# A change to a kernel

A Trainium2 kernel in raw Bass. Each change is traced through the code before it is run; then its result is given, and at the end why.

## The inputs

From the reference program:

~~~python
kernel_name = 'mk_adj_ffn_d1_adj_r2_5cd2df'
~~~

The reference program's inputs, by name, type and shape:

~~~text
x: float32 [8, 1024, 128]
adj: int32 [1024, 1024]
L0_gnn_Wq: float32 [128, 128]
L0_gnn_bq: float32 [128]
L0_gnn_Wk: float32 [128, 128]
L0_gnn_bk: float32 [128]
L0_gnn_Wv: float32 [128, 128]
L0_gnn_bv: float32 [128]
L0_gnn_Wo: float32 [128, 128]
L0_gnn_bo: float32 [128]
L0_gnn_gamma: float32 [128]
L0_gnn_beta: float32 [128]
L0_ffn_Wg: float32 [128, 8]
L0_ffn_bg: float32 [8]
L0_ffn_W1: float32 [8, 128, 256]
L0_ffn_b1: float32 [8, 256]
L0_ffn_W2: float32 [8, 256, 128]
L0_ffn_b2: float32 [8, 128]
~~~

## The kernel

This version passes the check below. Parts that the changes do not touch are left out, as marked.

~~~python
import collections
from contextlib import ExitStack
import numpy as np
import concourse.bass as bass
from concourse import mybir
F32 = mybir.dt.float32
BF16 = mybir.dt.bfloat16
I32 = mybir.dt.int32
U32 = mybir.dt.uint32
ALU = mybir.AluOpType
ACT = mybir.ActivationFunctionType
AXIS = mybir.AxisListType
P = 128
BATCH, SEQ, D = 8, 1024, 128
HEADS, DH = 4, 32
EXPERTS, HIDDEN = 8, 256
BLOCK = 512
TILES = BLOCK // P
TOKENS = BATCH * SEQ
BLOCKS = TOKENS // BLOCK
CHUNKS = SEQ // P
STEPS = BLOCKS * CHUNKS
SQUARES = BLOCK // DH
LN_EPS = 1e-5
SCORE_SCALE = 1.0 / float(np.sqrt(DH))
CLIP = 10.0 * float(np.sqrt(DH))
LAG = 2
E_RING = 3
PARTS = 12
PAIRS = [(a, b) for a in range(EXPERTS) for b in range(a + 1, EXPERTS)]
NP = len(PAIRS)
ROOM = TOKENS // P + 1
SPARE = NP * ROOM
ROW = 260
ID_AT = 2 * D
NOWHERE = 1 << 20
FFN_TILES = (TOKENS + NP * (P - 1)) // P
WAY_IN = HIDDEN + 2
WIDE = WAY_IN + HIDDEN
XT_RING, XN_RING, W_RING, H_RING, O_RING = 9, 3, 3, 3, 6
COPIED_ACT = 12
def sure(v):
    return (v + 1) * TILES - NP * (P - 1) // P
GROUPS = [(12, 0, sure(12)), (14, sure(12), sure(14)), (15, sure(14), FFN_TILES)]
REST = len(GROUPS) - 1
GROUP_OF = {at: g for g, (_, at, _) in enumerate(GROUPS)}
MASKED_AT = GROUPS[REST][1]
LONGEST = max(end - at for _, at, end in GROUPS)
SLOTS = FFN_TILES + 2
SPREAD = [0, 1, 4, 9, 15, 22, 32, 34]
SPAN = SPREAD[-1] + 1
LOWEST = -3.0e38
def code_of(a, b):
    return float(SPREAD[a] + SPREAD[b])
def need(eng, sem, value):
    if value > 0:
        eng.wait_ge(sem, value)
LATE = BLOCKS - 2
def is_block(u):
    return 0 <= u < BLOCKS
def done(u):
    return min(max(u + 1, 0), BLOCKS)
def graph_transformer_layer(nc, x, adjT, wqT, bq, wkT, bk, wvT, bv, woT, bo, gamma, beta,
                            wg, bg, w1, b1T, w2, b2, out):
    ctx = ExitStack()
    with ctx:
        def sb(name, shape, dt=F32):
            return ctx.enter_context(nc.sbuf_tensor(name, shape, dt))
        def sem(name):
            return ctx.enter_context(nc.semaphore(name))
        def sems(name, n):
            return [sem(f"{name}_{k}") for k in range(n)]
        def bank(name, shape):
            return ctx.enter_context(nc.psum_tensor(name, shape, F32))
        x_blocks = x.rearrange("b n d -> (b n) d").rearrange("(v t p) d -> v p t d", t=TILES, p=P)
        out_rows = out.rearrange("b n d -> (b n) d")
        sorted_tiles = nc.dram_tensor("sorted_rows", (SPARE + 1, P, ROW), F32).ap()
        sorted_rows = sorted_tiles.rearrange("a p d -> (a p) d")
        ident = sb("ident", [P, P])
        tri = sb("tri", [P, P], BF16)
        all_ones = sb("all_ones", [P, P], BF16)
# ... lines 82 to 91 left out
        W_Q, W_K, W_V, W_O = range(4)
# ... lines 93 to 105 left out
        b2_rep = sb("b2_rep", [P, EXPERTS, D])
        near = sb("near", [P, 6 * SEQ])
        near_u = near[:].bitcast(U32)
        x_in, xn = (near[:, k * SEQ:(k + 1) * SEQ].rearrange("p (a t d) -> p a t d", a=2, t=TILES) for k in (3, 4))
        xnT = near[:, 5 * SEQ:6 * SEQ].rearrange("p (a n) -> p a n", a=2)
        xnT_bo = sb("xnT_bo", [P, 4, BLOCK])
        q_last, k_last = sb("q_last", [P, BLOCK]), sb("k_last", [P, SEQ])
        v_last = sb("v_last", [P, CHUNKS, D])
        qT = [q_last[:], near[:, 0:BLOCK], near[:, BLOCK:2 * BLOCK]]
        kT = [near[:, SEQ:2 * SEQ], k_last[:]]
        v_sb = [near[:, 2 * SEQ:3 * SEQ].rearrange("p (c d) -> p c d", d=D), v_last[:]]
        e = sb("e", [P, E_RING, HEADS, BLOCK])
        ctx_part = sb("ctx_part", [P, PARTS, SQUARES, DH])
# ... lines 119 to 134 left out
        NG = len(GROUPS)
# ... lines 136 to 161 left out
        owner = sb("owner", [NP, NG, LONGEST])
        table = sb("table", [1, FFN_TILES, 4], I32)
        ln = {}
        both = {name: sb(f"ln13_{name}", [P, 2 * TILES, size])
                for name, size in (("mv", 3), ("minus", 1), ("var", 1), ("rstd", 1), ("shift", 1))}
        for n in ("1", "2", "3"):
            if n == "2":
                of = {name: sb(f"ln2_{name}", [P, TILES, size])
                      for name, size in (("mv", 3), ("minus", 1), ("var", 1), ("rstd", 1), ("shift", 1))}
            else:
                at = int(n) // 3 * TILES
                of = {name: both[name][:, at:at + TILES, :] for name in both}
            ln[n] = dict(stats=sb(f"ln{n}_stats", [P, TILES, 6]), **of,
                         s_stats=sem(f"ln{n}_stats_ready"), s_mv=sem(f"ln{n}_mv_ready"),
                         s_minus=sem(f"ln{n}_minus_ready"), s_var=sem(f"ln{n}_var_ready"),
                         s_rstd=sem(f"ln{n}_rstd_ready"), s_shift=sem(f"ln{n}_shift_ready"),
                         s_out=sem(f"ln{n}_out_ready"), name=n)
        scores_ps = bank("scores_ps", [P, HEADS, BLOCK])
        ctx_ps = bank("ctx_ps", [P, BLOCK])
        z_ps = bank("z_ps", [P, BLOCK])
        job_ps = [bank(f"job_ps{k}", [P, BLOCK]) for k in range(2)]
        def turned_x2_ps(v):
            return job_ps[1] if v < LATE - 2 else job_ps[0]
        def rank_ps(v):
            return job_ps[0] if v in (12, 14) else job_ps[1]
        def turned_ps(v):
            return job_ps[1] if v == 1 else job_ps[0]
        def k_ps(v):
            return job_ps[1] if v <= 1 else job_ps[0]
        def v_ps(v):
            return job_ps[1] if v == 1 else job_ps[0]
        def q_ps(v):
            return (ctx_ps, job_ps[1], job_ps[0])[min(v, 2)]
        table_ps = [job_ps[0]] + [job_ps[1]] * (len(GROUPS) - 1)
        twice_ps = table_ps[REST][:, 2 * P:2 * P + GROUPS[REST][2] - GROUPS[REST][1]]
        experts, part_flat = bound_mem[:, 0, :], bound_mem[:, 1, :]
        B2_SPAN = (EXPERTS - 1) * WIDE + D
        b2_pair = sb("b2_pair", [P, B2_SPAN])
        xt_at = [6 * SEQ + (k - XT_RING) * ROW for k in range(XT_RING)]
        e_flat = e[:].rearrange("p a b c -> p (a b c)")
        xT_at = [k * P for k in range(XN_RING)]
        hid_at = [xT_at[-1] + P + k * 4 * P for k in range(H_RING)]
        o_at = [hid_at[-1] + 4 * P + k * D for k in range(O_RING)]
        wc_at = [k * 2 * WAY_IN for k in range(W_RING)]
        x2b_at = [W_RING * 2 * WAY_IN + k * D for k in range(2)]
        x_loaded = sems("x_loaded", 2)
        post_loaded = sems("post_loaded", 2)
# ... lines 209 to 267 left out
        table_filled, table_ready = sem("table_filled"), sem("table_ready")
        xt_loaded = sems("xt_loaded", XT_RING)
        xt_filled = sem("xt_filled")
        xt_turned = sem("xt_turned")
        w_copied, w_copied_act = sem("w_copied"), sem("w_copied_act")
        hidden_pre = sem("hidden_pre")
        hidden_ready = sem("hidden_ready")
        y_ready = sem("y_ready")
        x2b_ready = sem("x2b_ready")
        o_ready = sem("o_ready")
        out_stored = sems("out_stored", XT_RING)
        both_minus, both_rstd = sem("both_minus_ready"), sem("both_rstd_ready")
        HALF0_D = CHUNKS // 2
        block = ctx.enter_context(nc.Block())
        @block.sync
        def _(sp):
            def row(ap, n, parts=P):
                return ap.rearrange("(a n) -> a n", a=1).to_broadcast([parts, n])
            def column(ap):
                return ap.rearrange("(p a) -> p a", a=1)
            def load_x(v):
                need(sp, ln["1"]["s_out"], v - 1)
                sp.dma_start(x_in[:, v % 2], x_blocks[v]).then_inc(x_loaded[v % 2], 16)
# ... lines 291 to 311 left out
            def load_post(v):
                need(sp, x2_ready, v - 1)
                sp.dma_start(x_post[:, v % 2], x_blocks[v]).then_inc(post_loaded[v % 2], 16)
# ... lines 315 to 332 left out
            sp.wait_ge(q_filled, BLOCKS)
            for i in range(FFN_TILES):
                if i in GROUP_OF:
                    g = GROUP_OF[i]
                    sp.wait_ge(table_ready, g + 1)
                    for k in range(3):
                        sp.wait_ge(scattered[k], 16 * TILES * len(range(k, GROUPS[g][0] + 1, 3)))
                if i == XT_RING:
                    load_post(BLOCKS - 1)
                at = sp.value_load(table[0:1, i, 0:1], min_val=0, max_val=SPARE * P)
                r = i % XT_RING
                need(sp, out_stored[r], 16 * (i // XT_RING))
                sp.dma_start(near[:, xt_at[r]:xt_at[r] + ROW], sorted_rows[bass.ds(at, P), :])\
                    .then_inc(xt_loaded[r], 16)
            for r in range(XT_RING):
                sp.wait_ge(out_stored[r], 16 * len(range(r, FFN_TILES, XT_RING)))
        @block.tensor
        def _(pe):
            def scores(s):
# ... lines 352 to 357 left out
                for h in range(HEADS):
                    rows_of = slice(DH * h, DH * (h + 1))
                    ins = pe.matmul(scores_ps[:, h, :], kT[u // 2 % 2][rows_of, j * P:(j + 1) * P],
                                    qT[u % 3][rows_of, :], start=True, stop=True)
                ins.then_inc(score_ready, 1)
            def context(s):
# ... lines 364 to 368 left out
                for h in range(HEADS):
                    rows_of = slice(DH * h, DH * (h + 1))
                    ins = pe.matmul(ctx_ps[rows_of, :], v_sb[u // 2 % 2][:, j, rows_of], e[:, s % E_RING, h, :],
                                    start=True, stop=True)
                ins.then_inc(ctx_ready, 1)
                if j == 0:
                    need(pe, z_turned, u)
                for h in range(HEADS):
                    rows_of = slice(DH * h, DH * (h + 1))
                    ins = pe.matmul(z_ps[rows_of, :], one_column[:, j, :], e[:, s % E_RING, h, :],
                                    start=j == 0, stop=j == CHUNKS - 1, skip_group_check=True)
                ins.then_inc(z_added, 1)
            def turn_xn(v):
                pe.wait_ge(ln["1"]["s_out"], v + 1)
                need(pe, one_hot_ready, done(v - 5))
                if v == 1:
                    pe.wait_ge(k_ready, 1)
                if v == 2:
                    pe.wait_ge(v_ready, 1)
                for t in range(TILES):
                    ins = pe.transpose(turned_ps(v)[:, t * P:(t + 1) * P], xn[:, v % 2, t, :], ident[:])
                ins.then_inc(xnT_filled, 1)
            def keys(v):
                if v == 0:
                    pe.wait_ge(xnT_ready, 1)
                    pe.wait_ge(bias_ready, 1)
                else:
                    pe.wait_ge(xnT_bo_ready, v + 1)
                pe.matmul(k_ps(v)[:], w_proj[:, W_K, :], xnT[:, v % 2, :], start=True, stop=True)\
                    .then_inc(k_filled, 1)
            def values(v):
                pe.wait_ge(k_ready, v + 1)
                if v == 0:
                    pe.wait_ge(xnT_bo_ready, 1)
                for t in range(TILES):
                    cols = slice(t * P, (t + 1) * P)
                    ins = pe.matmul(v_ps(v)[:, cols], xnT[:, v % 2, cols], w_proj[:, W_V, :], start=True, stop=True)
                ins.then_inc(v_filled, 1)
            def queries(v):
                need(pe, v_ready, v + 1 if v else 0)
                pe.matmul(q_ps(v)[:], w_proj[:, W_Q, :], xnT[:, v % 2, :], start=True, stop=True)\
                    .then_inc(q_filled, 1)
            def turn_xn2(v):
# ... lines 412 to 418 left out
                for t in range(TILES):
                    ins = pe.transpose(turned_x2_ps(v)[:, t * P:(t + 1) * P], x_rows[:, v % 3, t, 0:D], ident[:])
                ins.then_inc(xn2T_filled, 1)
            def gate(v):
                pe.wait_ge(xn2T_ready, v + 1)
                need(pe, q_ready, done(v + 4))
                if v == 0:
                    pe.wait_ge(gates_spread, 1)
                for t in range(TILES):
                    ins = pe.matmul(job_ps[0][:, t * SPAN:(t + 1) * SPAN], xn2T[:, t * P:(t + 1) * P], wg_sb[:],
                                    start=True, stop=True)
                ins.then_inc(gate_filled, 1)
            def rank(v):
                pe.wait_ge(one_hot_ready, v + 1)
                if v == 15:
                    pe.wait_ge(table_ready, 2)
                if rank_ps(v) is job_ps[1]:
                    need(pe, ln["2"]["s_out"], done(v if v == 13 else v + 1))
                to = rank_ps(v)[:, 0:(TILES + 1) * NP].rearrange("p (t n) -> p t n", n=NP)
                pe.matmul(to[:, 0:TILES, :], tri[:], one_hot[:], start=True, stop=False, skip_group_check=True)
                pe.matmul(to[:, TILES, :], all_ones[:], one_hot[:, TILES - 1, :], start=False, stop=False,
                          skip_group_check=True)
                for t in range(TILES - 1):
                    pe.matmul(to[:, t + 1:TILES + 1, :], all_ones[:],
                              one_hot[:, t:t + 1, :].to_broadcast([P, TILES - t, NP]),
                              start=False, stop=False, skip_group_check=True)
                if v == 0:
                    pe.wait_ge(ranks_begun, 1)
                before = first_rank[0:1] if v == 0 else totals[:, (v - 1) % 2]
                pe.matmul(to[:], one_row[:], before.to_broadcast([1, TILES + 1, NP]), start=False, stop=True,
                          skip_group_check=True).then_inc(rank_filled, 1)
            def project(v, tiles=range(TILES)):
                pe.wait_ge(ctxT_ready, v + 1)
                need(pe, ranks_ready, done(v - 1 if v == 14 else v - 2))
                if v <= LATE - 2:
                    need(pe, xn2T_ready, v)
                if v == 15:
                    pe.wait_ge(ln["2"]["s_out"], 15)
                pe.wait_ge(xnT_bo_ready, v + 1)
                for t in tiles:
                    cols = slice(t * P, (t + 1) * P)
                    pe.transpose(job_ps[1][:, cols], xnT_bo[:, v % 4, cols], ident[:])
                    ins = pe.matmul(job_ps[1][:, cols], ctxT[:, cols], w_proj[:, W_O, :], start=False, stop=True,
                                    skip_group_check=True)
                if TILES - 1 in tiles:
                    ins.then_inc(proj_filled, 1)
# ... lines 465 to 476 left out
                ins.then_inc(n_col_filled, 1)
            def ends(g):
                pe.wait_ge(t_col_ready, g + 1)
                pe.matmul(table_ps[g][0:NP, 8:9], tri_pairs[:], t_col[:, g:g + 1], start=True, stop=True)\
                    .then_inc(end_filled, 1)
            def lookup(g):
                n = GROUPS[g][2] - GROUPS[g][1]
                pe.wait_ge(owner_ready, g + 1)
                pe.wait_ge(row_of_ready, g + 1)
                to = table_ps[g][0:1, 16:16 + 4 * n].rearrange("a (k i) -> a k i", k=4)
                if g == REST:
                    pe.wait_ge(twice_own_ready, 1)
                    pe.matmul(twice_ps, all_ones[0:NP, :], twice_own[:, 0:n], start=True, stop=True)
                pe.matmul(to[:, 0, :], one_column[0:NP, 0, 0:1], row_of[:, g, 0:n], start=True, stop=True)
                for k in range(3):
                    ins = pe.matmul(to[:, 1 + k, :], offsets[:, k:k + 1], owner[:, g, 0:n], start=True, stop=True)
                ins.then_inc(table_filled, 1)
            def turn_tile(i):
                r = i % XT_RING
                pe.wait_ge(xt_loaded[r], 16 * (i // XT_RING + 1))
                need(pe, xt_turned, i - 1)
                if i == 0:
                    pe.wait_ge(clipped, STEPS)
                pe.transpose(scores_ps[:, 2 + i % 2, 0:P], near[:, xt_at[r]:xt_at[r] + D], ident[:])\
                    .then_inc(xt_filled, 1)
            def first_product(i):
                pe.wait_ge(xt_turned, i + 1)
                need(pe, hidden_ready, 4 * (i - 1))
                xT = e_flat[:, xT_at[i % XN_RING]:xT_at[i % XN_RING] + P]
                for k in range(4):
                    if k % 2 == 0:
                        if i < COPIED_ACT:
                            pe.wait_ge(w_copied_act, 2 * i + 1 + k // 2)
                        else:
                            pe.wait_ge(w_copied, 2 * (i - COPIED_ACT) + 1 + k // 2)
                    at = wc_at[i % W_RING] + k // 2 * WAY_IN + k % 2 * P
                    ins = pe.matmul(scores_ps[:, i % 2, k * P:(k + 1) * P], part_flat[:, at:at + P], xT,
                                    start=True, stop=True)
                ins.then_inc(hidden_pre, 1)
            ways_out = {}
            def load_ways_out(i):
                if i in GROUP_OF:
                    pe.wait_ge(table_ready, GROUP_OF[i] + 1)
                if i == 0:
                    pe.wait_ge(experts_loaded, 16 * 4)
                _, ways_out[i] = nc.values_load_multi_w_load_instructions(
                    table[0:1, i, 1:3], engines=(mybir.EngineType.PE,), min_val=0, max_val=(EXPERTS - 1) * WIDE,
                    skip_runtime_bounds_check_because="a tile has one pair or none, and these are its constants")
            def second_product(i):
                to = (ctx_ps, z_ps)[i % 2][:, 0:D]
                need(pe, o_ready, i - 1)
                if i == 0:
                    pe.wait_ge(ctx_turned, STEPS)
                if i == 1:
                    pe.wait_ge(z_turned, BLOCKS)
                for k in range(4):
                    pe.wait_ge(hidden_ready, 4 * i + k + 1)
                    h_at = hid_at[i % H_RING] + k * P
                    w_out = experts[:, WAY_IN + k % 2 * D:WAY_IN + k % 2 * D + (EXPERTS - 1) * WIDE + D]
                    ins = pe.matmul(to, e_flat[:, h_at:h_at + P], w_out[:, bass.ds(ways_out[i][k // 2], D)],
                                    start=k == 0, stop=k == 3)
                ins.then_inc(y_ready, 1)
            pe.wait_ge(ident_ready, 1)
            pe.wait_ge(proj_loaded, 16 * 8)
            pe.matmul(job_ps[1][:, 0:1], w_proj[:, W_O, :], bv_sb[:], start=True, stop=True).then_inc(bias_filled, 1)
            turn_xn(0)
            keys(0)
            queries(0)
            for u in range(BLOCKS):
                for j in range(CHUNKS):
                    s = u * CHUNKS + j
# ... lines 548 to 597 left out
            for k in range(SLOTS):
                if k < FFN_TILES:
                    turn_tile(k)
                if k < LAG:
# ... lines 602 to 606 left out
                if k == 12:
                    project(15)
                if k == 13:
                    rank(14)
                if k == 16:
                    columns(1)
                if k == 18:
                    ends(1)
                if k == 20:
                    turn_xn2(15)
                if k == 21:
                    lookup(1)
                if k == 23:
                    rank(15)
                if k == 24:
                    columns(2)
                if k == 26:
                    ends(2)
                if k == 29:
                    lookup(2)
                if k >= 2:
                    load_ways_out(k - 2)
                if 1 <= k <= FFN_TILES:
                    first_product(k - 1)
                if k == 2:
                    rank(13)
                if k == 11:
                    gate(14)
                if k == 21:
                    gate(15)
                if k >= 2:
                    second_product(k - 2)
                if k == 2:
                    project(14)
        @block.scalar
        def _(act):
            def exponentials(s):
                act.wait_ge(clipped, s + 1)
                every = e[:, s % E_RING]
                nc.scalar.activation(every, every, ACT.Exp, scale=SCORE_SCALE).then_inc(exp_done, 1)
            def normalise(l, v, dst, src):
                act.wait_ge(l["s_shift"], v + 1)
                for t in range(TILES):
                    ins = nc.scalar.activation(dst[:, t, :], src[:, t, :], ACT.Identity, bias=l["shift"][:, t, :],
                                               scale=l["rstd"][:, t, :])
                ins.then_inc(l["s_out"], 1)
            def normalise_x(v):
                need(act, xnT_filled, v - 1)
                normalise(ln["1"], v, xn[:, v % 2], x_in[:, v % 2])
            def normalise_proj(v):
                need(act, x2_ready, v)
                normalise(ln["2"], v, n2, job_ps[1][:].rearrange("p (t d) -> p t d", d=D))
            def normalise_x2(v):
                normalise(ln["3"], v, x_rows[:, v % 3, :, 0:D], x_rows[:, v % 3, :, D:2 * D])
            def drain_xnT(v):
                act.wait_ge(xnT_filled, v + 1)
                nc.scalar.activation(xnT[:, v % 2, :], turned_ps(v)[:], ACT.Copy).then_inc(xnT_ready, 1)
                need(act, proj_filled, done(v - 4))
                if v == 0:
                    act.wait_ge(bias_ready, 1)
                nc.scalar.activation(xnT_bo[:, v % 4, :], turned_ps(v)[:], ACT.Identity, bias=bo_all[:, 0:1])\
                    .then_inc(xnT_bo_ready, 1)
            def drain_k(v):
                act.wait_ge(k_filled, v + 1)
                need(act, clipped, CHUNKS * 2 * (v // 2 - 1))
                nc.scalar.activation(kT[v // 2 % 2][:, v % 2 * BLOCK:(v % 2 + 1) * BLOCK], k_ps(v)[:], ACT.Identity,
                                     bias=bk_sb[:, 0:1]).then_inc(k_ready, 1)
            def drain_v(v):
                act.wait_ge(v_filled, v + 1)
                need(act, ctx_ready, CHUNKS * 2 * (v // 2 - 1))
                nc.scalar.activation(v_sb[v // 2 % 2][:, v % 2 * TILES:(v % 2 + 1) * TILES, :],
                                     v_ps(v)[:].rearrange("p (t d) -> p t d", d=D), ACT.Copy).then_inc(v_ready, 1)
            def drain_q(v):
                act.wait_ge(q_filled, v + 1)
                need(act, clipped, CHUNKS * (v - 2))
                nc.scalar.activation(qT[v % 3], q_ps(v)[:], ACT.Identity, bias=bq_sb[:, 0:1])\
                    .then_inc(q_ready, 1)
            def drain_xn2T(v):
                act.wait_ge(xn2T_filled, v + 1)
                need(act, gate_filled, v)
                nc.scalar.activation(xn2T[:], turned_x2_ps(v)[:], ACT.Copy).then_inc(xn2T_ready, 1)
            def drain_turned(i):
                act.wait_ge(xt_filled, i + 1)
                need(act, hidden_pre, i - XN_RING + 1)
                at = xT_at[i % XN_RING]
                nc.scalar.activation(e_flat[:, at:at + P], scores_ps[:, 2 + i % 2, 0:P], ACT.Copy)\
                    .then_inc(xt_turned, 1)
            ways_in = {}
            def load_ways_in(i):
                if i in GROUP_OF:
                    act.wait_ge(table_ready, GROUP_OF[i] + 1)
                _, ways_in[i] = nc.values_load_multi_w_load_instructions(
                    table[0:1, i, 1:3], engines=(mybir.EngineType.Activation,), min_val=0,
                    max_val=(EXPERTS - 1) * WIDE,
                    skip_runtime_bounds_check_because="a tile has one pair or none, and these are its constants")
            def copy_weights(i):
                if i == 0:
                    act.wait_ge(clipped, STEPS)
                    act.wait_ge(experts_loaded, 16 * 4)
                need(act, y_ready, i - W_RING + 1)
                for k in range(2):
                    at = wc_at[i % W_RING] + k * WAY_IN
                    nc.scalar.activation(part_flat[:, at:at + WAY_IN], experts[:, bass.ds(ways_in[i][k], WAY_IN)],
                                         ACT.Copy).then_inc(w_copied_act, 1)
            def gelus(i):
                need(act, y_ready, i - H_RING + 1)
                act.wait_ge(hidden_pre, i + 1)
                for k in range(4):
                    bias_at = wc_at[i % W_RING] + k // 2 * WAY_IN + HIDDEN + k % 2
                    h_at = hid_at[i % H_RING] + k * P
                    nc.scalar.activation(e_flat[:, h_at:h_at + P], scores_ps[:, i % 2, k * P:(k + 1) * P], ACT.Gelu,
                                         bias=part_flat[:, bias_at:bias_at + 1]).then_inc(hidden_ready, 1)
            act.wait_ge(half_ready, 1)
            nc.scalar.activation(minus_one[:], minus_half[:], ACT.Copy, scale=2.0).then_inc(one_ready, 1)
            act.wait_ge(proj_loaded, 16 * 8)
            act.wait_ge(ident_ready, 1)
            normalise_x(0)
            drain_xnT(0)
            drain_k(0)
            drain_q(0)
            normalise_x(1)
            drain_v(0)
            for u in range(BLOCKS):
                for j in range(CHUNKS):
                    s = u * CHUNKS + j
                    exponentials(s)
                    if u == 0:
                        if j == 1:
                            drain_xnT(1)
                            normalise_x(2)
                        if j == 2:
# ... lines 738 to 767 left out
            for k in range(SLOTS):
                if k == 0:
                    act.wait_ge(z_added, STEPS - 1)
                if k == E_RING - 1:
                    act.wait_ge(z_added, STEPS)
                if k < FFN_TILES:
                    drain_turned(k)
                if k < COPIED_ACT:
                    load_ways_in(k)
                    copy_weights(k)
                if k == 5:
                    normalise_proj(14)
                if k == 9:
                    normalise_x2(14)
                if k == 11:
                    drain_xn2T(14)
                if k == 15:
                    normalise_proj(15)
                if k == 19:
                    normalise_x2(15)
                if k == 21:
                    drain_xn2T(15)
                if 1 <= k <= FFN_TILES:
                    gelus(k - 1)
        @block.vector
        def _(dve):
            def begin_statistics(l, v, src):
                need(dve, l["s_out"], v)
                for t in range(TILES):
                    ins = dve.bn_stats(l["stats"][:, t, :], src[:, t, :])
                ins.then_inc(l["s_stats"], 1)
            def end_statistics(l, v):
                dve.wait_ge(l["s_stats"], v + 1)
                for t in range(TILES):
                    ins = dve.bn_aggr(l["mv"][:, t, 0:2], l["stats"][:, t, :])
                ins.then_inc(l["s_mv"], 1)
                dve.wait_ge(l["s_mv"], v + 1)
                if v == 0:
                    dve.wait_ge(ident_ready, 1)
                dve.tensor_reduce(l["var"][:, :, 0], l["mv"][:, :, 1:3], AXIS.X, ALU.add).then_inc(l["s_var"], 1)
            def statistics(l, v, src):
                begin_statistics(l, v, src)
                end_statistics(l, v)
            def prepare_bound(half, c):
                dve.wait_ge(adj_loaded[2 * half + c // 4], 16)
                dve.tensor_scalar(bound[:, half, c, :], bound_i[:, half, c, :], 0.0, 2 * CLIP, ALU.not_equal, ALU.mult)\
                    .then_inc(bound_raw_d, 1)
                dve.wait_ge(bound_raw_d, c + 1)
                dve.tensor_scalar(bound[:, half, c, :], bound[:, half, c, :], CLIP, None, ALU.subtract)\
                    .then_inc(bound_d, 1)
            def clip(s):
# ... lines 819 to 823 left out
                need(dve, z_added, s - E_RING + 1)
                to = bound[:, u % 2, j:j + 1, :].to_broadcast([P, HEADS, BLOCK])
                dve.wait_ge(score_ready, s + 1)
                dve.scalar_tensor_tensor(out=e[:, s % E_RING], in0=scores_ps[:], scalar=-CLIP, in1=to,
                                         op0=ALU.max, op1=ALU.min).then_inc(clipped, 1)
            def turn(s):
                dve.wait_ge(ctx_ready, s + 1)
                u, j = divmod(s - PARTS, CHUNKS)
                if u >= 0:
                    need(dve, ctx_added, (CHUNKS - 1) * u + max(j, 1))
                dve.transpose(ctx_part[:, s % PARTS, :, :].rearrange("p a b -> p (a b)"), ctx_ps[:])\
                    .then_inc(ctx_turned, 1)
            def invert_sums(v):
                dve.wait_ge(z_added, CHUNKS * (v + 1))
                dve.transpose(z_part[:].rearrange("p a b -> p (a b)"), z_ps[:]).then_inc(z_turned, 1)
                dve.wait_ge(z_turned, v + 1)
                need(dve, ctx_scaled, CHUNKS // 2 * (v - 1))
                dve.reciprocal(z_inv[:, v % 2].rearrange("p k s a -> p s (k a)"), z_part[:, :, 0:CHUNKS])\
                    .then_inc(z_inverted, 1)
            def scale_last(j):
                at = (CHUNKS * (BLOCKS - 1) + j) % PARTS
                pair = ctx_part[:, at:at + 2]
                dve.wait_ge(z_inverted, BLOCKS)
                dve.wait_ge(ctx_turned, STEPS)
                dve.tensor_tensor(pair, pair, z_inv[:, (BLOCKS - 1) % 2, j:j + 2].to_broadcast([P, 2, SQUARES, DH]),
                                  ALU.mult).then_inc(last_scaled, 1)
            def add_last(j):
                v = BLOCKS - 1
                to, at = ctx_sum[:, v % 2], (CHUNKS * v + j) % PARTS
                dve.wait_ge(last_scaled, j // 2 + 1)
                if j == 1:
                    need(dve, ctxT_ready, v - 1)
                    first = ctx_part[:, at - 1]
                else:
                    dve.wait_ge(ctx_added, (CHUNKS - 1) * v + j - 1)
                    first = to
                dve.tensor_tensor(to, first, ctx_part[:, at], ALU.add).then_inc(ctx_added, 1)
            def turn_sum(v):
                dve.wait_ge(ctx_added, (CHUNKS - 1) * (v + 1))
                need(dve, proj_filled, v)
                dve.transpose(ctxT[:], ctx_sum[:, v % 2].rearrange("p a b -> p (a b)")).then_inc(ctxT_ready, 1)
# ... lines 865 to 895 left out
            def sum_biases(a):
                if a == 0:
                    dve.wait_ge(rows_loaded, 16 * 5)
                at, n = PAIRS.index((a, a + 1)), EXPERTS - 1 - a
                dve.tensor_tensor(b2_pair[:, at * D:(at + n) * D].rearrange("p (n d) -> p n d", d=D),
                                  b2_rep[:, a + 1:EXPERTS, :], b2_rep[:, a:a + 1, :].to_broadcast([P, n, D]),
                                  ALU.add).then_inc(b2_paired, 1)
            def count_rows(g):
                v = GROUPS[g][0]
                last = totals[:, v % 2, 0, :]
                dve.wait_ge(ranks_ready, v + 1)
                dve.tensor_tensor(n_row[:, g, :], last, first_rank[0:1, 0, :], ALU.subtract).then_inc(n_row_ready, 1)
# ... lines 908 to 938 left out
            def find_rows(g):
                one, n = slice(g, g + 1), GROUPS[g][2] - GROUPS[g][1]
                dve.wait_ge(owner_ready, g + 1)
                if g == REST:
                    dve.tensor_scalar(ahead_col[:], from_col[:, one], back_col[:, one], None, ALU.subtract)\
                        .then_inc(ahead_ready, 1)
                dve.tensor_scalar(row_in[:, g, 0:n], edge[:, 1, 0:n], from_col[:, one], back_col[:, one],
                                  ALU.add, ALU.min).then_inc(row_in_ready, 1)
                if g == REST:
                    dve.wait_ge(ahead_ready, 1)
                    dve.tensor_scalar(twice[:, 0:n], edge[:, 1, 0:n], ahead_col[:], 0.0, ALU.add, ALU.max)\
                        .then_inc(twice_ready, 1)
                dve.wait_ge(row_in_ready, g + 1)
                dve.scalar_tensor_tensor(out=row_of[:, g, 0:n], in0=row_in[:, g, 0:n], scalar=home[:],
                                         in1=owner[:, g, 0:n], op0=ALU.add, op1=ALU.mult).then_inc(row_of_ready, 1)
                if g == REST:
                    dve.wait_ge(twice_ready, 1)
                    dve.tensor_tensor(twice_own[:, 0:n], twice[:, 0:n], owner[:, g, 0:n], ALU.mult)\
                        .then_inc(twice_own_ready, 1)
                if g < REST:
                    dve.tensor_scalar(left_col[:, one], begin_col[:, one], -1.0, float(n), ALU.mult, ALU.add)\
                        .then_inc(left_ready, 1)
                    dve.wait_ge(left_ready, g + 1)
                    dve.scalar_tensor_tensor(out=fit_col[:, one], in0=left_col[:, one], scalar=0.0, in1=t_col[:, one],
                                             op0=ALU.max, op1=ALU.min).then_inc(fit_ready, 1)
                    dve.wait_ge(fit_ready, g + 1)
                    dve.tensor_tensor(done_col[:, g + 1:g + 2], done_col[:, one], fit_col[:, one], ALU.add)\
                        .then_inc(done_ready, 1)
            def write_table(g):
                at, end = GROUPS[g][1:]
                n = end - at
                dve.wait_ge(table_filled, g + 1)
                of = table_ps[g][0:1, 16:16 + 4 * n].rearrange("a (k i) -> a k i", k=4)
                dve.tensor_scalar(table[:, at:end, 0], of[:, 0, :], float(SPARE * P), None, ALU.add)
                if g == REST:
                    dve.tensor_scalar(mask[:, 0:n], twice_ps, row_number[:], float(NOWHERE), ALU.is_gt, ALU.mult)\
                        .then_inc(mask_ready, 1)
                dve.tensor_copy(table[:, at:end, 1:4].rearrange("a i k -> a k i"), of[:, 1:4, :])\
                    .then_inc(table_ready, 1)
            offsets_of = {}
            def load_offsets(i):
                if i in GROUP_OF:
                    dve.wait_ge(table_ready, GROUP_OF[i] + 1)
                first = 1 if i >= COPIED_ACT else 3
                _, loaded = nc.values_load_multi_w_load_instructions(
                    table[0:1, i, first:4], engines=(mybir.EngineType.DVE,), min_val=0, max_val=(EXPERTS - 1) * WIDE,
                    skip_runtime_bounds_check_because="a tile has one pair or none, and these are its constants")
                offsets_of[i] = [None] * (first - 1) + list(loaded)
            def copy_weights(i):
                need(dve, y_ready, i - W_RING + 1)
                for k in range(2):
                    at = wc_at[i % W_RING] + k * WAY_IN
                    dve.tensor_copy(part_flat[:, at:at + WAY_IN], experts[:, bass.ds(offsets_of[i][k], WAY_IN)])\
                        .then_inc(w_copied, 1)
            def add_bias(i):
                x2_at, at = xt_at[i % XT_RING] + D, x2b_at[i % 2]
                dve.wait_ge(xt_filled, i + 1)
                need(dve, o_ready, i - 1)
                if i == 0:
                    dve.wait_ge(b2_paired, EXPERTS - 1)
                dve.tensor_tensor(part_flat[:, at:at + D], near[:, x2_at:x2_at + D],
                                  b2_pair[:, bass.ds(offsets_of[i][2], D)], ALU.add).then_inc(x2b_ready, 1)
            def finish(i):
                dve.wait_ge(y_ready, i + 1)
                dve.wait_ge(x2b_ready, i + 1)
                if i >= O_RING:
                    dve.wait_ge(out_stored[(i - O_RING) % XT_RING], 16 * ((i - O_RING) // XT_RING + 1))
                at = o_at[i % O_RING]
                dve.tensor_tensor(e_flat[:, at:at + D], (ctx_ps, z_ps)[i % 2][:, 0:D],
                                  part_flat[:, x2b_at[i % 2]:x2b_at[i % 2] + D], ALU.add).then_inc(o_ready, 1)
            def statistics_x(v):
                dve.wait_ge(x_loaded[v % 2], 16 * (v // 2 + 1))
                statistics(ln["1"], v, x_in[:, v % 2])
            statistics_x(0)
            dve.wait_ge(bias_filled, 1)
            dve.scalar_tensor_tensor(out=bo_all[:], in0=job_ps[1][:, 0:1], scalar=float(CHUNKS), in1=bo_sb[:],
                                     op0=ALU.mult, op1=ALU.add).then_inc(bias_ready, 1)
            statistics_x(1)
            for c in range(HALF0_D):
                prepare_bound(0, c)
            for u in range(BLOCKS):
                for j in range(CHUNKS):
                    s = u * CHUNKS + j
                    clip(s)
                    if s >= LAG:
                        turn(s - LAG)
                    if s == 0:
                        statistics_x(2)
                    if u == 0 and j >= HALF0_D:
# ... lines 1028 to 1064 left out
            for k in range(SLOTS):
                if COPIED_ACT <= k < FFN_TILES:
                    copy_weights(k)
                if k == 1:
                    turn(STEPS - 2)
                    choose(13)
                if k == 2:
                    turn(STEPS - 1)
                    invert_sums(15)
                if k + 1 < FFN_TILES:
                    load_offsets(k + 1)
                if k == 2:
                    turn_sum(14)
                    place(13)
                if k == 3:
                    dve.wait_ge(proj_filled, 15)
                    statistics(ln["2"], 14, proj_rows)
                if k in (4, 5, 6):
                    scale_last(2 * k - 8)
                if k == 7:
                    dve.wait_ge(x2_ready, 15)
                    statistics(ln["3"], 14, x_rows[:, 14 % 3, :, D:2 * D])
                if k == 8:
                    scale_last(6)
                if k == 13:
                    dve.wait_ge(proj_filled, 16)
                    statistics(ln["2"], 15, proj_rows)
                if k >= 2:
                    add_bias(k - 2)
                if 5 <= k <= 9:
                    add_last(k - 4)
                if k == 9:
                    add_last(6)
                if k == 10:
                    add_last(7)
                    turn_sum(15)
                if k == 11:
                    choose(14)
                if k == 14:
                    place(14)
                    count_rows(1)
                if k == 16:
                    count_tiles(1)
                if k == 16:
                    dve.wait_ge(x2_ready, 16)
                    statistics(ln["3"], 15, x_rows[:, 15 % 3, :, D:2 * D])
                if k == 18:
                    find_owners(1)
                if k == 19:
                    find_rows(1)
                if k == 21:
                    write_table(1)
                    choose(15)
                if k == 23:
                    place(15)
                    count_rows(2)
                if k == 24:
                    count_tiles(2)
                if k == 26:
                    find_owners(2)
                if k == 27:
                    find_rows(2)
                if k == 29:
                    write_table(2)
                if k >= 2:
                    finish(k - 2)
        @block.gpsimd
        def _(pool):
            nc.gpsimd.memset(minus_half[:], -0.5).then_inc(half_ready, 1)
            nc.gpsimd.memset(ident[:], 0.0)
            for n in ("1", "2", "3"):
                nc.gpsimd.memset(ln[n]["mv"][:, :, 2:3], LN_EPS)
            nc.gpsimd.memset(one_row[:], 1.0)
            nc.gpsimd.memset(one_column[:], 0.0)
            nc.gpsimd.memset(tri[:], 1.0)
            nc.gpsimd.memset(tri_pairs[:], 1.0)
            nc.gpsimd.memset(pad_row[:], 0.0)
            nc.gpsimd.memset(wg_sb[:], 0.0)
            nc.gpsimd.memset(bg_row[:], LOWEST)
            nc.gpsimd.memset(x_rows[:, :, :, ID_AT:ROW], 0.0)
            nc.gpsimd.memset(done_col[:, 0:1], 0.0).then_inc(pool_cleared, 1)
            pool.wait_ge(pool_cleared, 1)
            nc.gpsimd.affine_select(out=ident[:], in_=ident[:], compare_op=ALU.not_equal, fill=1.0, base=0,
                                    pattern=[[-1, P]], channel_multiplier=1).then_inc(ident_ready, 1)
            def pool_consts():
                for k in range(CHUNKS):
# ... lines 1151 to 1178 left out
            def prepare_bound(half, c):
                n = c - HALF0_D if half == 0 else HALF0_D + c
                pool.wait_ge(adj_loaded[2 * half + c // 4], 16)
                nc.gpsimd.tensor_scalar(bound[:, half, c, :], bound_i[:, half, c, :], 0.0, -2 * CLIP, ALU.is_equal, ALU.mult)\
                    .then_inc(bound_raw_p, 1)
                pool.wait_ge(bound_raw_p, n + 1)
                nc.gpsimd.tensor_scalar(bound[:, half, c, :], bound[:, half, c, :], CLIP, None, ALU.add)\
                    .then_inc(bound_p, 1)
# ... lines 1187 to 1212 left out
            def scatter(v, tiles=range(TILES)):
                pool.wait_ge(slot_ready, v + 1)
                pool.wait_ge(ln["3"]["s_out"], v + 1)
                pool.wait_ge(id_ready, v + 1)
                for t in tiles:
                    nc.gpsimd.indirect_dma_start(
                        out=sorted_rows, out_offset=bass.IndirectOffsetOnAxis(ap=slot[:, v % 2, t:t + 1], axis=0),
                        in_=x_rows[:, v % 3, t, :], in_offset=None).then_inc(scattered[v % 3], 16)
# ... lines 1221 to 1231 left out
            def add_beta(v):
                pool.wait_ge(post_loaded[v % 2], 16 * (v // 2 + 1))
                nc.gpsimd.tensor_tensor(x_post[:, v % 2], x_post[:, v % 2], beta_row, ALU.add).then_inc(beta_added, 1)
            def scale(v, j):
                if j == 0:
                    pool.wait_ge(z_inverted, v + 1)
                    pool.wait_ge(ctx_turned, CHUNKS * (v + 1))
                at = (CHUNKS * v + j) % PARTS
                pair = ctx_part[:, at:at + 2]
                nc.gpsimd.tensor_tensor(pair, pair, z_inv[:, v % 2, j:j + 2].to_broadcast([P, 2, SQUARES, DH]),
                                        ALU.mult).then_inc(ctx_scaled, 1)
            def add_context(v, j):
                to, at = ctx_sum[:, v % 2], (CHUNKS * v + j) % PARTS
                pool.wait_ge(ctx_scaled, CHUNKS // 2 * v + j // 2 + 1)
                if j == 1:
                    need(pool, ctxT_ready, v - 1)
                    first = ctx_part[:, at - 1]
                else:
                    pool.wait_ge(ctx_added, (CHUNKS - 1) * v + j - 1)
                    first = to
                nc.gpsimd.tensor_tensor(to, first, ctx_part[:, at], ALU.add).then_inc(ctx_added, 1)
            def mask_id(i):
                r, of = i % XT_RING, i - MASKED_AT
                if of == 0:
                    pool.wait_ge(mask_ready, 1)
                pool.wait_ge(xt_loaded[r], 16 * (i // XT_RING + 1))
                id_u = near_u[:, xt_at[r] + ID_AT:xt_at[r] + ID_AT + 1]
                nc.gpsimd.tensor_tensor(id_u, id_u, mask[:, of:of + 1], ALU.add).then_inc(id_masked, 1)
            def store(i):
                pool.wait_ge(o_ready, i + 1)
                need(pool, id_masked, i - MASKED_AT + 1)
                r = i % XT_RING
                at, id_at = o_at[i % O_RING], xt_at[r] + ID_AT
                nc.gpsimd.indirect_dma_start(
                    out=out_rows, out_offset=bass.IndirectOffsetOnAxis(ap=near_u[:, id_at:id_at + 1], axis=0),
                    in_=e_flat[:, at:at + D], in_offset=None, bounds_check=TOKENS - 1, oob_is_err=False)\
                    .then_inc(out_stored[r], 16)
            root(ln["1"], 0)
# ... lines 1270 to 1322 left out
            for k in range(SLOTS):
# ... lines 1324 to 1327 left out
                if k == 4:
                    add_residual(14)
                if k == 8:
                    scatter(13, (2, 3))
                if k == 7:
                    root(ln["3"], 14)
                if k == 9:
                    add_beta(15)
                if k == 13:
                    root(ln["2"], 15)
                if k == 15:
                    add_residual(15)
                if k == 16:
                    root(ln["3"], 15)
                if k in (17, 18):
                    scatter(14, (0, 1) if k == 17 else (2, 3))
                if k in (24, 25):
                    scatter(15, (2 * k - 48, 2 * k - 47))
                if MASKED_AT <= k - 1 < FFN_TILES:
                    mask_id(k - 1)
                if k >= 2:
                    store(k - 2)
def kernel(x, adj, L0_gnn_Wq, L0_gnn_bq, L0_gnn_Wk, L0_gnn_bk, L0_gnn_Wv, L0_gnn_bv, L0_gnn_Wo, L0_gnn_bo,
           L0_gnn_gamma, L0_gnn_beta, L0_ffn_Wg, L0_ffn_bg, L0_ffn_W1, L0_ffn_b1, L0_ffn_W2, L0_ffn_b2):
    import concourse.bacc as bacc
    from concourse.bass_utils import run_bass_kernel_spmd
    laid = dict(x=x, adjT=np.asarray(adj).T, wqT=np.asarray(L0_gnn_Wq).T, bq=L0_gnn_bq,
                wkT=np.asarray(L0_gnn_Wk).T, bk=L0_gnn_bk, wvT=np.asarray(L0_gnn_Wv).T, bv=L0_gnn_bv,
                woT=np.asarray(L0_gnn_Wo).T, bo=L0_gnn_bo, gamma=L0_gnn_gamma, beta=L0_gnn_beta,
                wg=L0_ffn_Wg, bg=L0_ffn_bg, w1=L0_ffn_W1,
                b1T=np.asarray(L0_ffn_b1).reshape(EXPERTS * 2, P).T, w2=L0_ffn_W2, b2=L0_ffn_b2)
    nc = bacc.Bacc("TRN2", target_bir_lowering=False, num_devices=1)
    arrays, args = {}, []
    for name, value in laid.items():
        a = np.ascontiguousarray(value)
        arrays[f"in_{name}"] = a
        args.append(nc.dram_tensor(f"in_{name}", a.shape, mybir.dt.from_np(a.dtype), kind="ExternalInput").ap())
    out = nc.dram_tensor("out", (BATCH, SEQ, D), F32, kind="ExternalOutput").ap()
    graph_transformer_layer(nc, *args, out)
    results = run_bass_kernel_spmd(nc, [arrays], core_ids=[0])
    return results.results[0]["out"]
~~~

## The check

Each version is built for the chip and then run in the instruction-level simulator with its race detector on. The run must end, and the outputs must be finite and agree with the reference within bounds. A version can fail by a data race, a semaphore race, a deadlock, NaN or inf, wrong values, a read of memory that it has not written, or a refusal by the build. The simulator fills memory that was never written with NaN and refuses most reads of bytes that still belong to an earlier tile.

## Change 1, to the kernel above

~~~diff
--- before.py
+++ after.py
@@ -37,7 +37,9 @@
 FFN_TILES = (TOKENS + NP * (P - 1)) // P
 WAY_IN = HIDDEN + 2
 WIDE = WAY_IN + HIDDEN
-XT_RING, XN_RING, W_RING, H_RING, O_RING = 9, 3, 3, 3, 6
+XT_RING, XN_RING, W_RING, H_RING, O_RING = 9, 4, 5, 4, 6
+FIRST, SECOND = 2, 4
+TURNED_RING, HIDDEN_RING, Y_RING = 4, 3, 4
 COPIED_ACT = 12
 def sure(v):
     return (v + 1) * TILES - NP * (P - 1) // P
@@ -46,7 +48,7 @@
 GROUP_OF = {at: g for g, (_, at, _) in enumerate(GROUPS)}
 MASKED_AT = GROUPS[REST][1]
 LONGEST = max(end - at for _, at, end in GROUPS)
-SLOTS = FFN_TILES + 2
+SLOTS = FFN_TILES + SECOND
 SPREAD = [0, 1, 4, 9, 15, 22, 32, 34]
 SPAN = SPREAD[-1] + 1
 LOWEST = -3.0e38
@@ -182,6 +184,13 @@
         job_ps = [bank(f"job_ps{k}", [P, BLOCK]) for k in range(2)]
         def turned_x2_ps(v):
             return job_ps[1] if v < LATE - 2 else job_ps[0]
+        def turned_tile_ps(i):
+            return scores_ps[:, HIDDEN_RING, i % TURNED_RING * P:(i % TURNED_RING + 1) * P]
+        def hidden_ps(i, k):
+            return scores_ps[:, i % HIDDEN_RING, k * P:(k + 1) * P]
+        def y_ps(i):
+            at = i % Y_RING // 2 * D
+            return (ctx_ps, z_ps)[i % 2][:, at:at + D]
         def rank_ps(v):
             return job_ps[0] if v in (12, 14) else job_ps[1]
         def turned_ps(v):
@@ -494,14 +503,14 @@
             def turn_tile(i):
                 r = i % XT_RING
                 pe.wait_ge(xt_loaded[r], 16 * (i // XT_RING + 1))
-                need(pe, xt_turned, i - 1)
+                need(pe, xt_turned, i - TURNED_RING + 1)
                 if i == 0:
                     pe.wait_ge(clipped, STEPS)
-                pe.transpose(scores_ps[:, 2 + i % 2, 0:P], near[:, xt_at[r]:xt_at[r] + D], ident[:])\
+                pe.transpose(turned_tile_ps(i), near[:, xt_at[r]:xt_at[r] + D], ident[:])\
                     .then_inc(xt_filled, 1)
             def first_product(i):
                 pe.wait_ge(xt_turned, i + 1)
-                need(pe, hidden_ready, 4 * (i - 1))
+                need(pe, hidden_ready, 4 * (i - HIDDEN_RING + 1))
                 xT = e_flat[:, xT_at[i % XN_RING]:xT_at[i % XN_RING] + P]
                 for k in range(4):
                     if k % 2 == 0:
@@ -510,7 +519,7 @@
                         else:
                             pe.wait_ge(w_copied, 2 * (i - COPIED_ACT) + 1 + k // 2)
                     at = wc_at[i % W_RING] + k // 2 * WAY_IN + k % 2 * P
-                    ins = pe.matmul(scores_ps[:, i % 2, k * P:(k + 1) * P], part_flat[:, at:at + P], xT,
+                    ins = pe.matmul(hidden_ps(i, k), part_flat[:, at:at + P], xT,
                                     start=True, stop=True)
                 ins.then_inc(hidden_pre, 1)
             ways_out = {}
@@ -523,8 +532,8 @@
                     table[0:1, i, 1:3], engines=(mybir.EngineType.PE,), min_val=0, max_val=(EXPERTS - 1) * WIDE,
                     skip_runtime_bounds_check_because="a tile has one pair or none, and these are its constants")
             def second_product(i):
-                to = (ctx_ps, z_ps)[i % 2][:, 0:D]
-                need(pe, o_ready, i - 1)
+                to = y_ps(i)
+                need(pe, o_ready, i - Y_RING + 1)
                 if i == 0:
                     pe.wait_ge(ctx_turned, STEPS)
                 if i == 1:
@@ -624,18 +633,18 @@
                     ends(2)
                 if k == 29:
                     lookup(2)
-                if k >= 2:
-                    load_ways_out(k - 2)
-                if 1 <= k <= FFN_TILES:
-                    first_product(k - 1)
+                if k >= SECOND:
+                    load_ways_out(k - SECOND)
+                if 0 <= k - FIRST < FFN_TILES:
+                    first_product(k - FIRST)
                 if k == 2:
                     rank(13)
                 if k == 11:
                     gate(14)
                 if k == 21:
                     gate(15)
-                if k >= 2:
-                    second_product(k - 2)
+                if k >= SECOND:
+                    second_product(k - SECOND)
                 if k == 2:
                     project(14)
         @block.scalar
@@ -689,7 +698,7 @@
                 act.wait_ge(xt_filled, i + 1)
                 need(act, hidden_pre, i - XN_RING + 1)
                 at = xT_at[i % XN_RING]
-                nc.scalar.activation(e_flat[:, at:at + P], scores_ps[:, 2 + i % 2, 0:P], ACT.Copy)\
+                nc.scalar.activation(e_flat[:, at:at + P], turned_tile_ps(i), ACT.Copy)\
                     .then_inc(xt_turned, 1)
             ways_in = {}
             def load_ways_in(i):
@@ -714,7 +723,7 @@
                 for k in range(4):
                     bias_at = wc_at[i % W_RING] + k // 2 * WAY_IN + HIDDEN + k % 2
                     h_at = hid_at[i % H_RING] + k * P
-                    nc.scalar.activation(e_flat[:, h_at:h_at + P], scores_ps[:, i % 2, k * P:(k + 1) * P], ACT.Gelu,
+                    nc.scalar.activation(e_flat[:, h_at:h_at + P], hidden_ps(i, k), ACT.Gelu,
                                          bias=part_flat[:, bias_at:bias_at + 1]).then_inc(hidden_ready, 1)
             act.wait_ge(half_ready, 1)
             nc.scalar.activation(minus_one[:], minus_half[:], ACT.Copy, scale=2.0).then_inc(one_ready, 1)
@@ -787,8 +796,8 @@
                     normalise_x2(15)
                 if k == 21:
                     drain_xn2T(15)
-                if 1 <= k <= FFN_TILES:
-                    gelus(k - 1)
+                if 0 <= k - FIRST < FFN_TILES:
+                    gelus(k - FIRST)
         @block.vector
         def _(dve):
             def begin_statistics(l, v, src):
@@ -1004,7 +1013,7 @@
                 if i >= O_RING:
                     dve.wait_ge(out_stored[(i - O_RING) % XT_RING], 16 * ((i - O_RING) // XT_RING + 1))
                 at = o_at[i % O_RING]
-                dve.tensor_tensor(e_flat[:, at:at + D], (ctx_ps, z_ps)[i % 2][:, 0:D],
+                dve.tensor_tensor(e_flat[:, at:at + D], y_ps(i),
                                   part_flat[:, x2b_at[i % 2]:x2b_at[i % 2] + D], ALU.add).then_inc(o_ready, 1)
             def statistics_x(v):
                 dve.wait_ge(x_loaded[v % 2], 16 * (v // 2 + 1))
@@ -1089,8 +1098,8 @@
                 if k == 13:
                     dve.wait_ge(proj_filled, 16)
                     statistics(ln["2"], 15, proj_rows)
-                if k >= 2:
-                    add_bias(k - 2)
+                if k >= SECOND:
+                    add_bias(k - SECOND)
                 if 5 <= k <= 9:
                     add_last(k - 4)
                 if k == 9:
@@ -1126,8 +1135,8 @@
                     find_rows(2)
                 if k == 29:
                     write_table(2)
-                if k >= 2:
-                    finish(k - 2)
+                if k >= SECOND:
+                    finish(k - SECOND)
         @block.gpsimd
         def _(pool):
             nc.gpsimd.memset(minus_half[:], -0.5).then_inc(half_ready, 1)
@@ -1345,8 +1354,8 @@
                     scatter(15, (2 * k - 48, 2 * k - 47))
                 if MASKED_AT <= k - 1 < FFN_TILES:
                     mask_id(k - 1)
-                if k >= 2:
-                    store(k - 2)
+                if k >= SECOND:
+                    store(k - SECOND)
 def kernel(x, adj, L0_gnn_Wq, L0_gnn_bq, L0_gnn_Wk, L0_gnn_bk, L0_gnn_Wv, L0_gnn_bv, L0_gnn_Wo, L0_gnn_bo,
            L0_gnn_gamma, L0_gnn_beta, L0_ffn_Wg, L0_ffn_bg, L0_ffn_W1, L0_ffn_b1, L0_ffn_W2, L0_ffn_b2):
     import concourse.bacc as bacc
~~~

### Trace

1. Diff inventory.
- Constants: XN_RING 3→4, W_RING 3→5, H_RING 3→4. New are FIRST=2, SECOND=4, TURNED_RING=4, HIDDEN_RING=3, Y_RING=4. SLOTS becomes 95.
- New helpers: `turned_tile_ps` (bank 3 of scores_ps, four 128-column slots), `hidden_ps` (banks 0–2), `y_ps` (two 128-column slots in each of ctx_ps and z_ps).
- PE: `turn_tile`, `first_product` and `second_product` take the new places and looser waits on xt_turned, hidden_ready and o_ready; the slots shift.
- ACT: `drain_turned` and `gelus` read the new places; gelus moves to k-2.
- DVE: `finish` reads `y_ps(i)`; add_bias and finish move to k-4.
- Pool: store moves to k-4.

2. Space inside e_flat, which has 3*4*512 = 6144 columns. xT takes 4*128 = 512, hidden 4*512 up to 2560, o 6*128 up to 3328. This fits. In part_flat, weights take 5*516 = 2580 and x2b ends at 2836. The exact declaration of bound_mem is left out, but its half holds `experts`, which is sliced to 7*514+514 = 4098 or so columns, so 2836 fits.

3. Does the new layout of e_flat touch attention data still in use? STEPS=128. Step 126 sits in e slot 0 (columns 0–2047), step 127 in slot 1 (2048–4095). ACT at k=0 waits z_added 127, so xT slots 0 and 1 may be written. The first gelu now comes at k=2, after `if k == E_RING - 1: act.wait_ge(z_added, STEPS)`. hid_at[3]=2048 is written by gelus(3) at k=5, and o_at[0]=2560 by finish(0), behind y_ready 1 and so behind gelus(0). Closed by the k=2 wait.

4. SBUF ring reuse. Weights: copy_weights(i) waits y_ready i-4, so second_product(i-5) is finished, and it had waited for all four gelus of i-5, which are the last readers of the bias columns; tile 5 waits y_ready 1. xT: drain_turned(i) waits hidden_pre i-3, so first_product(i-4) has read slot i%4. Hidden: gelus(i) waits y_ready i-3, so second_product(i-4) is past. x2b stays at two slots, with add_bias waiting o_ready i-1. Each count matches its ring.

5. Deadlock across the deeper pipeline. At ACT slot k, copy_weights(k) needs second_product(k-5), PE slot k-1; that needs gelus(k-5), ACT slot k-3. SP loads tile k after store(k-9), Pool slot k-5, which needs finish(k-9), DVE slot k-5. DVE's copy_weights(k) for k≥12 needs PE slot k-1. The mixed jobs keep their order: project(15) at PE 12 needs turn_sum(15) at DVE 10, rank(14) at PE 13 needs choose(14) at DVE 11, lookup(2) at PE 29 needs find_rows(2) at DVE 27. The printed lines show no cycle.

6. Tail: k=94 runs second_product(90), finish(90), store(90); turn_tile, first_product, load_offsets and mask_id are bounded by FFN_TILES. All 91 tiles pass through. `offsets_of[i]` is loaded at k=i-1 and used by add_bias at k=i+4; that is a few more live registers on DVE, and nothing printed gives a limit.

7. Hidden banks. `hidden_ps(i,k)` uses bank i%3, and first_product(i) waits hidden_ready 4*(i-2), so gelus(i-3), the previous user of that bank, have all finished. For i=3 the value is 4, i.e. tile 0. PE and ACT never share one of these banks at once.

8. Turned bank. Can PE write bank 3 while ACT reads it? Before, tiles alternated banks 2 and 3, and `need(pe, xt_turned, i - 1)` made the drain of i-2 finish before its bank was written. Now all tiles lie in bank 3, and the wait is `need(pe, xt_turned, i - TURNED_RING + 1)`. For tile 1 it is -2, so no wait. Trip k=0: transpose(0) writes columns 0–127 and increments xt_filled; ACT then starts drain_turned(0). PE at k=1 runs transpose(1) into columns 128–255 of the same bank, all 128 partitions, waiting only on xt_loaded[1].

9. Does some other PE wait order the two? Before turn_tile(10), PE has run first_product(7), which waited xt_turned 8, i.e. drains 0 to 7. Drains 8 and 9 may be running while transpose(10) writes. At slot 1 there is no first_product yet; the left-out lines for k < LAG are not guessed at, but they cannot order the middle trips from k=30 on, where the printed slot holds only turn_tile, load_ways_out, first_product and second_product. In second_product(k-4) the hidden_ready wait concerns tile k-4. Nothing closes it: transpose(i) and the drain of i-1 are unordered in one bank.

10. The byte ranges are disjoint, but the Trainium skill's PSUM page states that two engines on one bank and quadrant at the same time raise PSUM_COLLISION even at disjoint columns, and asks for guards by bank × quadrant. Both accesses cover all four quadrants.

11. y banks, the same question. Tile 0 is ctx_ps columns 0–127, tile 2 ctx_ps 128–255. second_product(2) waits `o_ready, i - Y_RING + 1` = -1, so no wait; formerly 1, i.e. finish(0). finish(0) by DVE may read ctx_ps while PE writes tile 2 into it. For a middle tile i=40, o_ready 37 covers finish(36), while finish(38) reads the same bank. first_product(42), earlier in that PE slot, needs w_copied from DVE slot 42, but finish(38) is issued after that copy in the same DVE slot. Not ordered either.

12. Accumulation with two y slots in one bank: start at k=0 of tile 2 clears bits of the whole bank, yet tile 0's four products are already issued and complete in order on PE; the data stays. Values are not harmed by the flags.

13. Weighing. Rings, waits, tail and space hold. Two places lose the ordering by bank: bank 3 between transpose(i) and drain_turned(i-1), met from the first slots of the final loop, and ctx_ps/z_ps between second_product(i) and finish(i-2). Both are unordered accesses of two engines to one PSUM bank, the first being met earlier. The forecast is a PSUM bank conflict reported as a race; the remaining doubt is whether disjoint columns within a bank are counted.

Verdict before the run: it fails with a data race (chance of passing: 14 in 100).

### Result

The version failed with a data race.

~~~text
PsumBankConflict: PSUM bank conflict (core 0): Activation READ(scores_ps) and the earlier PE WRITE(scores_ps) both use PSUM bank 3, partitions 0-31, and nothing orders them: the earlier instruction is PE instruction #2002 and engine Activation is only synchronized with PE instructions through #1997.
Prior Instruction I-4191 :  PE Matmult wait:S[xt_loaded_1]>=16 out=[dt.float32@scores_ps_set+1664:[[2048, 128], [1, 128]]] in=[dt.float32@ident_set:[[128, 128], [1, 128]], dt.float32@near_set+4064:[[6144, 128], [1, 128]]] start_tensor_calc=True stop_tensor_calc=True is_transpose=True tile_size=(128, 128) tile_position=(0, 0)  update:S[xt_filled]++1
Current Instruction I-9494 : ACT Activation wait:S[xt_filled]>=1 out=[dt.float32@e_set:[[6144, 128], [1, 128]]] in=[dt.float32@scores_ps_set+1536:[[2048, 128], [1, 128]], 0, 1, 0] func=ActivationFunctionType.Copy  update:S[xt_turned]++1
~~~

## Trying a fix

Step 8 found it: offset 1664 is tile 1's transpose (PE #2002), offset 1536 is tile 0's drain, both bank 3; Activation's knowledge ends at #1997. Step 11 names the same slip in `ctx_ps`/`z_ps`. Rings must count banks: one turned, two y.

~~~diff
--- before.py
+++ after.py
@@ -40,5 +40,5 @@
 XT_RING, XN_RING, W_RING, H_RING, O_RING = 9, 4, 5, 4, 6
 FIRST, SECOND = 2, 4
-TURNED_RING, HIDDEN_RING, Y_RING = 4, 3, 4
+TURNED_RING, HIDDEN_RING, Y_RING = 1, 3, 2
 COPIED_ACT = 12
 def sure(v):
~~~

`turn_tile(i)` now waits for xt_turned i, so the drain of tile i-1 has left bank 3. `second_product(i)` waits for o_ready i-1, so `finish(i-2)` has left its bank. The new risk is deadlock: PE slot 1 needs the drain at ACT slot 0, which needs z_added 127, likely raised in PE slot 0. Later drains depend only on earlier PE slots. The three hidden banks, larger SBUF rings and FIRST/SECOND distances stay. Left-out job waits remain the main doubt. Chance of passing: 88 in 100.

The patched version passed the check.

The run confirms that one turned tile and two y tiles remove the reported conflict without a deadlock; it was not run on a chip. The patch cures the fault, giving up the overlap of transpose i with drain i-1; the y half was not tested alone. "Later drains depend only on earlier PE slots" is false: `drain_turned(k)` needs `turn_tile(k)`, PE slot k. The z_added timing was a guess at left-out lines.

## Why change 1 failed

Step 10's rule decides it: two engines' accesses must be ordered per bank and 32-partition quadrant. Before the change, `scores_ps[:, 2 + i % 2, 0:P]` alternated banks and `need(pe, xt_turned, i - 1)` completed drain i-2 before its bank was rewritten.

A run on a chip could go wrong: the Trainium skill's PSUM page says the colliding read mostly returns wrong data. How often the two overlap in this kernel was not run.

The trace in hindsight. Step 8 decided it, and its k=1 trip is the reported pair exactly. Step 9's count for tile 10 holds by the printed waits: first_product(7) waits xt_turned 8, so they leave drains 8 and 9 open before transpose(10).

Step 2 has one false sum: "7*514+514 = 4098 or so"; it is 4112, and 2836 still fits below it.

The result settles step 13's doubt, "whether disjoint columns within a bank are counted": they are.

Step 11's second fault follows from the code (o_ready 37 covers finish(36), not finish(38)) but no run shows it. The patched version does not have it: with Y_RING at 2 the wait is o_ready i-1, which completes finish(i-2) first. Step 9 set the left-out slot lines aside without resting on them.

To carry over. When a PSUM ring is deepened by packing several slots into one bank, recheck each producer's wait per bank and quadrant rather than per slot: accesses by two different engines, reads included, must be ordered when their slots share a bank and a quadrant, even if the slots differ.
